# Rescheduling of the setup products in phase 0 (new PSUM banks, later loads) and finer slicing of the layer-0 normalisation work between score tiles

A Trainium2 kernel in raw Bass, reviewed for correctness before it was run.

## The reference

~~~python
import numpy as np
import jax
import jax.numpy as jnp
def _softmax(x, axis=-1):
    return jax.nn.softmax(x, axis=axis)
def _gelu(x):
    return jax.nn.gelu(x, approximate=True)
def _silu(x):
    return jax.nn.silu(x)
def _sigmoid(x):
    return jax.nn.sigmoid(x)
def _layernorm(x, axis=-1, eps=1e-05):
    m = jnp.mean(x, axis=axis, keepdims=True)
    v = jnp.var(x, axis=axis, keepdims=True)
    return (x - m) / jnp.sqrt(v + eps)
def _scatter_add(tgt, idx, src, axis=0):
    return tgt.at[idx].add(src)
def _segment_sum(src, seg, n):
    return jax.ops.segment_sum(src, seg, n)
kernel_name = 'mk_adj_resnorm_d2_adj_r2_4db42d'
def setup_inputs(seed: int=0):
    np.random.seed(seed)
    _w = jnp.asarray
    def _rec_inputs():
        import jax
        import jax.numpy as jnp
        _gk = jax.random.key(seed)
        x = -0.0002928 + 1 * jax.random.normal(jax.random.fold_in(_gk, 1), (4096, 256), jnp.float32)
        _w = (1.0 + jnp.arange(4096, dtype=jnp.float32)) ** (-0.5)
        _w = _w / _w.mean()
        _pij = jnp.clip(0.00195312 * _w[:, None] * _w[None, :], 0.0, 1.0)
        _a = jax.random.uniform(jax.random.fold_in(_gk, 2), (4096, 4096)) < _pij
        adj = _a.astype(jnp.int32)
        return (x, adj)
    x, adj = _rec_inputs()
    def _L0_gnn_setup():
        import jax, jax.numpy as jnp
        import numpy as np
        EPS = 1e-08
        key = jax.random.key(seed)
        k1, k2, k3 = jax.random.split(key, 3)
        N, IN_DIM, OUT_DIM = (4096, 256, 256)
        h = jax.random.normal(k1, (N, IN_DIM), dtype=jnp.float32)
        adj = jax.random.randint(k2, (N, N), 0, 2, dtype=jnp.int32)
        W = jax.random.normal(k3, (OUT_DIM, IN_DIM), dtype=jnp.float32) * (1.0 / np.sqrt(IN_DIM))
        return {'h': h, 'adj': adj, 'W': W}
    _L0_gnn_all = _L0_gnn_setup()
    _L0_gnn_in = {k: v for k, v in _L0_gnn_all.items() if k in ('W',)}
    del _L0_gnn_all
    def _L1_gnn_setup():
        import jax, jax.numpy as jnp
        import numpy as np
        N, D_IN, D_OUT = (4096, 256, 256)
        key = jax.random.key(seed)
        ks = jax.random.split(key, 8)
        scale_in = 1.0 / np.sqrt(D_IN)
        scale_cat = 1.0 / np.sqrt(2 * D_OUT)
        return {'x': jax.random.normal(ks[0], (N, D_IN), dtype=jnp.float32), 'adj': jax.random.randint(ks[1], (N, N), 0, 2, dtype=jnp.int32), 'W_self': jax.random.uniform(ks[2], (D_IN, D_OUT), jnp.float32, -scale_in, scale_in), 'b_self': jax.random.uniform(ks[3], (D_OUT,), jnp.float32, -scale_in, scale_in), 'W_nb': jax.random.uniform(ks[4], (D_IN, D_OUT), jnp.float32, -scale_in, scale_in), 'b_nb': jax.random.uniform(ks[5], (D_OUT,), jnp.float32, -scale_in, scale_in), 'W_comb': jax.random.uniform(ks[6], (2 * D_OUT, D_OUT), jnp.float32, -scale_cat, scale_cat), 'b_comb': jax.random.uniform(ks[7], (D_OUT,), jnp.float32, -scale_cat, scale_cat)}
    _L1_gnn_all = _L1_gnn_setup()
    _L1_gnn_in = {k: v for k, v in _L1_gnn_all.items() if k in ('W_self', 'b_self', 'W_nb', 'b_nb', 'W_comb', 'b_comb')}
    del _L1_gnn_all
    return {'x': x, 'adj': adj, 'L0_gnn_W': _L0_gnn_in['W'], 'L1_gnn_W_self': _L1_gnn_in['W_self'], 'L1_gnn_b_self': _L1_gnn_in['b_self'], 'L1_gnn_W_nb': _L1_gnn_in['W_nb'], 'L1_gnn_b_nb': _L1_gnn_in['b_nb'], 'L1_gnn_W_comb': _L1_gnn_in['W_comb'], 'L1_gnn_b_comb': _L1_gnn_in['b_comb']}
def reference(x, adj, L0_gnn_W, L1_gnn_W_self, L1_gnn_b_self, L1_gnn_W_nb, L1_gnn_b_nb, L1_gnn_W_comb, L1_gnn_b_comb):
    import jax
    import jax.numpy as jnp
    def _L0_gnn_ref(h, adj, W):
        import jax, jax.numpy as jnp
        import numpy as np
        EPS = 1e-08
        Wh = h @ W.T
        N = Wh.shape[0]
        norms = jnp.linalg.norm(Wh, axis=1, keepdims=True)
        sim = Wh @ Wh.T / (norms * norms.T + EPS)
        mask = (adj > 0) | jnp.eye(N, dtype=bool)
        sim_masked = jnp.where(mask, sim, -jnp.inf)
        alpha = jax.nn.softmax(sim_masked, axis=1)
        return alpha @ Wh
    def _L1_gnn_ref(x, adj, W_self, b_self, W_nb, b_nb, W_comb, b_comb):
        import jax, jax.numpy as jnp
        import numpy as np
        N, D_IN, D_OUT = (4096, 256, 256)
        mask = (adj > 0).astype(x.dtype)
        deg = jnp.sum(mask, axis=1, keepdims=True)
        agg = mask @ x / jnp.maximum(deg, 1.0)
        self_f = x @ W_self + b_self
        nb_f = agg @ W_nb + b_nb
        combined = jnp.concatenate([self_f, nb_f], axis=-1)
        out = combined @ W_comb + b_comb
        return jax.nn.relu(out)
    x = _layernorm(x + _L0_gnn_ref(x, adj, L0_gnn_W), axis=-1)
    x = _layernorm(x + _L1_gnn_ref(x, adj, L1_gnn_W_self, L1_gnn_b_self, L1_gnn_W_nb, L1_gnn_b_nb, L1_gnn_W_comb, L1_gnn_b_comb), axis=-1)
    return x
_drawn_inputs = setup_inputs
def setup_inputs(seed=0):
    import zlib
    import numpy as np
    out = dict(_drawn_inputs(seed))
    spreads = {}
    factors = {'L1_gnn_b_self': 6.225, 'L1_gnn_b_nb': 5.271, 'L1_gnn_b_comb': 3.169}
    for name, (base, spread) in spreads.items():
        noise = np.random.default_rng([zlib.crc32(name.encode()), seed]).standard_normal(out[name].shape)
        drawn = base * np.exp(spread * noise) if base else spread * noise
        out[name] = jnp.asarray(drawn.astype(out[name].dtype))
    for name, factor in factors.items():
        out[name] = (out[name] * factor).astype(out[name].dtype)
    return out
~~~

## The kernel before

This version passed the check below.

Parts that the change does not touch are left out, as marked.

~~~python
from contextlib import ExitStack
import concourse.bass as bass
from concourse import mybir
F32, F16, F8, I32, U8 = (mybir.dt.float32, mybir.dt.float16, mybir.dt.float8e4, mybir.dt.int32,
                          mybir.dt.uint8)
ALU = mybir.AluOpType
ACT = mybir.ActivationFunctionType
AX = mybir.AxisListType
P = 128
N, D = 4096, 256
KD = D // P
NB = N // P
GB = 4
G = NB // GB
GW = GB * P
NPAIR = G // 2
HW = GW // 2
STEP_TILES = 2 * GB
DIRECT = {0: 0, 1: 1, 4: 2, 5: 3}
TURNED = {2: (0, 0), 3: (0, 1), 6: (1, 0), 7: (1, 1)}
MGROUP0_STEP = 4
AHEAD = 3
AUG = D + 2
COS_EPS = 1e-8
LN_EPS = 1e-5
UNIT_SCALE = 4096.0
PROB_SCALE = 4096.0
FEAT_RANGE = 16384.0
NORM_SCALE = 2048.0
EPS_MATTERS_BELOW = 0.5
# ... lines 31 to 40 left out
class Steps:
    def __init__(self, engine, semaphore, base):
        self.engine, self.semaphore, self.base, self.count = engine, semaphore, base, 0
    def step(self, instruction):
        instruction.then_inc(self.semaphore, 1)
        self.count += 1
        return self.base + self.count
    def join(self, value):
        self.engine.wait_ge(self.semaphore, value)
def gnn_program(nc, xT, x, adjT, w0T, w_selfT, b_self, w_nbT, b_nb, w_comb, b_comb, out):
    mask_spill = nc.dram_tensor("mask_spill", [G, P, NB, GW], U8, kind="Internal").ap()
    x1_spill = nc.dram_tensor("x1_spill", [G, P, GB, D], F32, kind="Internal").ap()
    norm_row_dram = nc.dram_tensor("norm_row_dram", [NB, P], F32, kind="Internal").ap()
# ... lines 54 to 59 left out
    with ctx:
        def sb(name, shape, dt):
            return ctx.enter_context(nc.sbuf_tensor(name, shape, dt))
        def sem(name):
            return ctx.enter_context(nc.semaphore(name))
# ... lines 65 to 136 left out
        ps = ctx.enter_context(nc.psum_tensor("ps", [P, 8, GW], F32))
# ... lines 138 to 141 left out
        def score_ps(tile):
            return ps[:, tile % 2, :]
        def turned_ps(u, width):
            return ps[:, 2 + u, 0:width]
        def attn_ps(q, width):
            return ps[:, 4 + q, 0:width]
        def agg_ps(q, width):
            return ps[:, (2 + q) % 4, 0:width]
        def tr_ps(slot):
# ... lines 151 to 198 left out
        attn_copied = sem("attn_copied")
        xres_loaded = sem("xres_loaded")
        moments_ready = sem("moments_ready")
        rstd_ready = sem("rstd_ready")
        x1_ready = sem("x1_ready")
        x1_stored = sem("x1_stored")
        feat_hi_step = sem("feat_hi_step")
        x1_ones_ready = sem("x1_ones_ready")
        summed_ready = sem("summed_ready")
        deg_step = sem("deg_step")
        dve_step = sem("dve_step")
        damp_step = sem("damp_step")
        mgroup_loaded = [sem(f"mgroup_loaded{i}") for i in range(2)]
        xb_loaded = [sem(f"xb_loaded{i}") for i in range(GB)]
        agg_done = sem("agg_done")
        rdeg_ready = sem("rdeg_ready")
        agg_ready = sem("agg_ready")
        tr_done = sem("tr_done")
        tr_ready = sem("tr_ready")
# ... lines 218 to 224 left out
        def _(sync):
# ... lines 226 to 249 left out
            for g in range(4, G):
                sync.wait_ge(wh_done, g - 3)
                load_xT(g)
            load_unit(0, 1, 0, 2)
            load_unit(0, 1, 1, 3)
            sync.wait_ge(norms_copied, 1)
            sync.dma_start(norm_row_dram[:, :], norm_row[:, :]).then_inc(norm_row_stored, 16)
            sync.wait_ge(norm_row_stored, 16)
# ... lines 258 to 282 left out
            for a in range(G):
                diagonal(a)
                if a < G - 2:
                    with sync.Fori(a + 1, G - 1) as b:
                        pair(a, b, False)
                if a < G - 1:
                    pair(a, G - 1, True)
                if a:
                    sync.wait_ge(x1_ready, a * GB)
                    sync.dma_start(x1_spill[a - 1], rows[:, :, :]).then_inc(x1_stored, 16)
                sync.dma_start(xres[:, :, :], x_v[a]).then_inc(xres_loaded, 16)
                if a == MGROUP0_STEP:
                    for i in range(4):
                        sync.wait_ge(mask_stored[i], 16 * ((tiles_before(1)[2] + 3 - i) // 4))
                    sync.wait_ge(setup_done, 1)
                    load_mgroup(0, 0)
            for i in range(4):
                sync.wait_ge(mask_stored[i], 16 * (G * NB // 2 // 4))
            sync.wait_ge(norm_bc_loaded, 16)
            sync.wait_ge(prob_ready, NB * G)
            load_mgroup(1, 1)
            sync.wait_ge(x1_ready, NB)
            sync.dma_start(x1_spill[G - 1], rows[:, :, :]).then_inc(x1_stored, 16)
            sync.wait_ge(x1_stored, 16 * G)
            def load_xb(ig, q):
# ... lines 308 to 310 left out
            def finish(ig, slot, last_pair):
                for q in range(GB):
                    wait_apart(sync, y_ready, ig * GB + q + 1, sync_passed)
                    sync.dma_start(out_v[ig * GB + q], rows[:, q, :]).then_inc(y_stored[q], 16)
                    if not (last_pair and slot == 1):
                        load_xb(ig + 1, q)
                if not last_pair:
                    load_mgroup(ig + 2, slot)
            with sync.Fori(0, NPAIR - 1) as pair:
                finish(pair * 2, 0, False)
                finish(pair * 2 + 1, 1, False)
            finish(G - 2, 0, True)
            finish(G - 1, 1, True)
            for q in range(GB):
                sync.wait_ge(y_stored[q], 16 * G)
        @block.gpsimd
        def _(pool):
            pool.memset(ident[:, :], 0.0).then_inc(consts_cleared, 1)
            pool.memset(ident16[:, :], 0.0).then_inc(consts_cleared, 1)
            pool.memset(ones[:, :], 1.0).then_inc(ones_ready, 1)
            pool.memset(tiny[:, :], 1e-36)
            pool.memset(unit_scale[:, :], UNIT_SCALE)
            pool.memset(ln_eps[:, :], LN_EPS)
            pool.memset(minus_half[:, :], -0.5).then_inc(ones_ready, 1)
            pool.wait_ge(consts_cleared, 2)
            for m in (ident, ident16):
                pool.affine_select(out=m[:, :], in_=m[:, :], compare_op=ALU.not_equal, fill=1.0, base=0,
                                   pattern=[[-1, P]], channel_multiplier=1).then_inc(consts_ready, 1)
            pool.wait_ge(ones_ready, 2)
            pool.dma_start(w_selfT_sb, w_selfT.rearrange("(k p) n -> p k n", p=P)).then_inc(setup_loaded, 16)
            pool.dma_start(w_nbT_sb, w_nbT.rearrange("(k p) n -> p k n", p=P)).then_inc(setup_loaded, 16)
            pool.dma_start(w_comb_sb, w_comb.rearrange("(k p) n -> p k n", p=P)).then_inc(setup_loaded, 16)
            with nc.allow_non_contiguous_dma(reason="biases as columns, the diagonal: single elements"):
                pool.dma_start(bias_col[:, 0:KD], b_self.rearrange("(k p) -> p k", p=P)).then_inc(setup_loaded, 16)
                pool.dma_start(bias_col[:, KD:2 * KD], b_nb.rearrange("(k p) -> p k", p=P)).then_inc(setup_loaded, 16)
                pool.dma_start(bias_comb[:, :], b_comb.rearrange("(a n) -> a n", a=1)).then_inc(setup_loaded, 16)
                pool.dma_start(adj_diag[:, :], adj_diag_v).then_inc(diag_loaded, 16)
            def norms(g):
                cols = slice(g * GB, (g + 1) * GB)
# ... lines 350 to 353 left out
                pool.wait_ge(pool_step, g * 3 + 2)
                pool.tensor_tensor(norm[:, cols], nsq[:, cols], rnorm[:, cols], ALU.mult).then_inc(pool_step, 1)
                pool.wait_ge(pool_step, g * 3 + 3)
                pool.tensor_tensor(unit_mul[:, cols], rnorm[:, cols], unit_scale[:, :], ALU.mult).then_inc(norm_ready, 1)
            for g in range(G):
                norms(g)
            def inv_std(b, q):
                pool.wait_ge(moments_ready, b + 1)
                pool.tensor_tensor(var_eps[:, q:q + 1], meanvar[:, q, 1:2], ln_eps[:, :], ALU.add).then_inc(pool_step, 1)
                pool.wait_ge(pool_step, PHASE0_POOL + 1 + b)
                pool.tensor_tensor(rstd[:, q:q + 1], var_eps[:, q:q + 1], minus_half[:, 0:1], ALU.pow).then_inc(rstd_ready, 1)
            with pool.Fori(0, 2 * G) as ig:
                for q in range(GB):
                    inv_std(ig * GB + q, q)
        @block.scalar
        def _(act):
            def squares(g):
                act.wait_ge(wh_copied, g + 1)
                wait(act, nsq_ready, g)
                for b in range(GB):
                    ins = act.activation(rows[:, b, :], wh_of(g)[:, b, :], ACT.Square,
                                         accum_out=nsq[:, g * GB + b:g * GB + b + 1])
                ins.then_inc(nsq_ready, 1)
            def unitT_out(g):
                act.wait_ge(unitT_done, g + 1)
                act.activation(unitT_hi[:, :, g * GW:(g + 1) * GW], unitT_ps(g % 2, 0), ACT.Copy).then_inc(unitT_hi_ready, 1)
            def unit_heads(g):
                act.wait_ge(norm_ready, g + 1)
                wait(act, unitT_done, g - 1)
                for b in range(GB):
                    ins = act.activation(unit[:, g % 2, 0, b, :], wh_of(g)[:, b, :], ACT.Copy,
                                         scale=unit_mul[:, g * GB + b:g * GB + b + 1])
                ins.then_inc(unit_hi_ready, 1)
            squares(0)
            squares(1)
            unit_heads(0)
            act.wait_ge(setup_done, 1)
            act.activation(mixw[:, 0:KD, :], ps[:, 5, :].rearrange("p (k n) -> p k n", k=KD), ACT.Copy).then_inc(setup_copied, 1)
            act.activation(mixw[:, KD:2 * KD, :], ps[:, 7, :].rearrange("p (k n) -> p k n", k=KD), ACT.Copy).then_inc(setup_copied, 1)
            act.activation(bias_bc[:, :], ps[:, 6, 0:D], ACT.Copy).then_inc(setup_copied, 1)
            for g in range(1, G):
                if g + 1 < G:
                    squares(g + 1)
                unit_heads(g)
                unitT_out(g - 1)
            act.wait_ge(flag_ready, 1)
            eps_matters = act.value_load(eps_flag[0:1, 0:1], min_val=0, max_val=1)
            def exponentials(t, f, r):
                wait_apart(act, score_done, t + 1, act_passed)
                with act.If(eps_matters == 1):
                    wait_apart(act, score_damped, f + 1, act_passed)
                wait(act, prob_ready, t - GB + 1)
                act.activation(expo[:, r, :], score_ps(r), ACT.Exp, scale=1.0 / (UNIT_SCALE * UNIT_SCALE)).then_inc(exp_ready, 1)
            def heads(t, s):
                act.wait_ge(prob_ready, t + 1)
                wait(act, attn_done, t - GB + 1)
                act.activation(prob_hi[:, s, :], prob[:, s, :], ACT.Copy, scale=PROB_SCALE).then_inc(prob_hi_ready, 1)
            def unit_mask(u_slot, s, stored):
                wait_apart(act, mask_stored[u_slot], stored, act_passed)
                act.activation(mask[:, u_slot, :], prob[:, s:s + 2, :].rearrange("p r i -> p (r i)"), ACT.Sign,
                               saturate=False).then_inc(mask_ready, 1)
            def diagonal(a):
                t0, f0, u0 = tiles_before(a)
# ... lines 417 to 450 left out
            def mean_and_transposes(b, q):
# ... lines 452 to 454 left out
                wait(act, tr_done, b - 1)
                act.activation(agg[:, slot, :], agg_ps(q, D), ACT.Copy, scale=rdeg[:, q:q + 1]).then_inc(agg_ready, 1)
                act.wait_ge(tr_done, b + 1)
                wait(act, dense_done, b - 1)
                act.activation(trT[:, slot].rearrange("p k i -> p (k i)"), tr_ps(slot), ACT.Copy).then_inc(tr_ready, 1)
            for q in range(GB):
                mean_and_transposes(q, q)
# ... lines 462 to 465 left out
        def _(dve):
            def widen_biases():
                dve.wait_ge(setup_loaded, 16 * 6)
                dve.wait_ge(ones_ready, 2)
                for k in range(2 * KD):
                    ins = dve.tensor_scalar(bias_wide[:, k, :], ones[:, :], bias_col[:, k:k + 1], None, ALU.mult)
                ins.then_inc(bias_wide_ready, 1)
            def copy_wh(g):
                dve.wait_ge(wh_done, g + 1)
                dve.tensor_copy(wh_of(g).rearrange("p (a b) d -> p a (b d)", a=2),
                                ps[:, 2 * (g % 2):2 * (g % 2) + 2, :]).then_inc(wh_copied, 1)
            def unit_tails(g):
                dve.wait_ge(unit_hi_ready, g + 1)
                dve.wait_ge(wh_copied, g + 1)
                for b in range(GB):
                    ins = dve.scalar_tensor_tensor(out=unit[:, g % 2, 1, b, :], in0=wh_of(g)[:, b, :],
                                                   scalar=unit_mul[:, g * GB + b:g * GB + b + 1],
                                                   in1=unit[:, g % 2, 0, b, :], op0=ALU.mult, op1=ALU.subtract)
                ins.then_inc(unit_ready, 1)
            def unitT_out(g):
                dve.wait_ge(unitT_done, g + 1)
                dve.tensor_copy(unitT_lo[:, :, g * GW:(g + 1) * GW], unitT_ps(g % 2, 1)).then_inc(unitT_lo_ready, 1)
            chain = Steps(dve, dve_step, 0)
            copy_wh(0)
            copy_wh(1)
            widen_biases()
            for g in range(G):
                if g + 2 < G:
                    copy_wh(g + 2)
                if g < G - 1:
                    unit_tails(g)
                if 0 < g < G - 1:
                    unitT_out(g - 1)
            dve.wait_ge(norm_ready, G)
            dve.reduce_max(extremes[:, 0:1], norm[:, :], AX.X)
            dve.tensor_reduce(extremes[:, 1:2], norm[:, :], AX.X, ALU.min).then_inc(extremes_ready, 1)
            dve.memset(feat_hi[:, :, D:D + 1], 1.0)
            dve.wait_ge(extremes_turned, 1)
            chain.join(chain.step(dve.reduce_max(scale_row[0:1, 2:3], ps[0:1, 2, 0:P], AX.X)))
            chain.join(chain.step(dve.tensor_scalar(scale_row[0:1, 1:2], scale_row[0:1, 2:3], 1e-30, 1.0 / FEAT_RANGE, ALU.max, ALU.mult)))
            dve.reciprocal(scale_row[0:1, 0:1], scale_row[0:1, 1:2]).then_inc(scale_row_ready, 1)
            chain.join(chain.step(dve.tensor_reduce(scale_row[0:1, 3:4], ps[0:1, 2, P:2 * P], AX.X, ALU.min)))
            dve.tensor_scalar(eps_flag[0:1, :], scale_row[0:1, 3:4], EPS_MATTERS_BELOW, None, ALU.is_lt).then_inc(flag_ready, 1)
            dve.tensor_copy(norm_row[:, :], ps[0:NB, 2, 2 * P:3 * P]).then_inc(norms_copied, 1)
            dve.wait_ge(scales_done, 1)
            dve.tensor_copy(scales[:, :], ps[:, 3, 0:2]).then_inc(scales_ready, 1)
            unit_tails(G - 1)
            dve.wait_ge(scales_ready, 1)
            def split_features(g):
                grp = bass.ds(g * GB, GB)
                dve.tensor_scalar(feat_hi[:, grp, 0:D], wh_of(g), scales[:, 0:1], None, ALU.mult).then_inc(feat_hi_step, 1)
                dve.wait_ge(feat_hi_step, g + 1)
                dve.scalar_tensor_tensor(out=feat_lo[:, grp, :], in0=wh_of(g), scalar=scales[:, 0:1],
                                         in1=feat_hi[:, grp, 0:D], op0=ALU.mult, op1=ALU.subtract).then_inc(feat_ready, 1)
            split_features(0)
            unitT_out(G - 2)
            dve.wait_ge(flag_ready, 1)
            eps_matters = dve.value_load(eps_flag[0:1, 0:1], min_val=0, max_val=1)
            def diagonal_weights():
                chain.join(chain.step(dve.tensor_scalar(diag_b[:, :], nsq[:, :], COS_EPS, None, ALU.add)))
                chain.join(chain.step(dve.reciprocal(diag_w[:, :], diag_b[:, :])))
                dve.tensor_tensor(diag_a[:, :], nsq[:, :], diag_w[:, :], ALU.mult).then_inc(diag_arg_ready, 1)
                dve.wait_ge(diag_loaded, 16)
                chain.join(chain.step(dve.tensor_scalar(diag_b[:, :], adj_diag[:, :], 0.0, -PROB_SCALE, ALU.is_gt, ALU.mult)))
                dve.wait_ge(diag_exp_ready, 1)
                chain.join(chain.step(dve.scalar_tensor_tensor(out=diag_w[:, :], in0=diag_b[:, :], scalar=PROB_SCALE,
                                                               in1=diag_e[:, :], op0=ALU.add, op1=ALU.mult)))
            def damping(a, jb, t, f, r):
                with dve.If(eps_matters == 1):
# ... lines 535 to 537 left out
                    n_j = norm[:, bass.ds(jb, 1)]
                    dve.tensor_scalar(damp[:, 0, :], n_i, n_j, COS_EPS, ALU.mult, ALU.add).then_inc(damp_step, 1)
                    dve.wait_ge(damp_step, f * 3 + 1)
                    dve.reciprocal(damp[:, 1, :], damp[:, 0, :]).then_inc(damp_step, 1)
                    dve.wait_ge(damp_step, f * 3 + 2)
                    dve.scalar_tensor_tensor(out=damp[:, 0, :], in0=n_i, scalar=n_j, in1=damp[:, 1, :],
                                             op0=ALU.mult, op1=ALU.mult).then_inc(damp_step, 1)
                    dve.wait_ge(damp_step, f * 3 + 3)
                    dve.tensor_tensor(score_ps(r), score_ps(r), damp[:, 0, :], ALU.mult).then_inc(score_damped, 1)
            def mask_direct(t, f, r, s, u, u_slot, loaded):
                dve.wait_ge(exp_ready, f + 1)
# ... lines 549 to 551 left out
                dve.scalar_tensor_tensor(out=prob[:, s, :], in0=adj_sb[:, u_slot, (s % 2) * GW:(s % 2 + 1) * GW], scalar=0.0,
                                         in1=expo[:, r, :], op0=ALU.is_gt, op1=ALU.mult).then_inc(prob_ready, 1)
            def mask_turned(t, s, u, u_slot, loaded):
                dve.wait_ge(score_done, t + 1)
# ... lines 556 to 558 left out
                dve.scalar_tensor_tensor(out=prob[:, s, :], in0=adj_sb[:, u_slot, (s % 2) * GW:(s % 2 + 1) * GW], scalar=0.0,
                                         in1=score_ps(s), op0=ALU.is_gt, op1=ALU.mult).then_inc(prob_ready, 1)
            def tails(t, s):
                dve.wait_ge(prob_hi_ready, t + 1)
                dve.wait_ge(prob_ready, t + 1)
                dve.scalar_tensor_tensor(out=prob_lo[:, s, :], in0=prob[:, s, :], scalar=PROB_SCALE, in1=prob_hi[:, s, :],
                                         op0=ALU.mult, op1=ALU.subtract).then_inc(prob_lo_ready, 1)
            def turned_out(a, b, h, t):
                wait_apart(dve, attn_done, t + 1, dve_passed)
                for u in range(2):
                    to = partial_of(b)[:, 2 * h + u, :]
                    if a == 0:
                        ins = dve.tensor_copy(to, turned_ps(u, D + 1))
                    else:
                        ins = dve.tensor_tensor(to, to, turned_ps(u, D + 1), ALU.add)
                    ins.then_inc(turned_copied, 1)
            def attention_out(a, t):
                dve.wait_ge(attn_done, t + 1)
                for q in range(GB):
                    dve.scalar_tensor_tensor(out=summed[:, q, 0:D + 1], in0=feat_hi[:, a * GB + q, 0:D + 1],
                                             scalar=diag_w[:, a * GB + q:a * GB + q + 1], in1=attn_ps(q, D + 1),
                                             op0=ALU.mult, op1=ALU.add).then_inc(attn_copied, 1)
            def softmax_scale(a):
                dve.wait_ge(attn_copied, (a + 1) * GB)
                if a:
                    chain.join(chain.step(dve.tensor_tensor(summed[:, :, 0:D + 1], summed[:, :, 0:D + 1], partial_of(a), ALU.add)))
                chain.join(chain.step(dve.reciprocal(rsum[:, :], summed[:, :, D])))
                chain.join(chain.step(dve.tensor_scalar(rsum_s[:, :], rsum[:, :], scales[:, 1:2], None, ALU.mult)))
            def residual_moments(a, q):
                chain.join(chain.step(dve.scalar_tensor_tensor(
                    out=summed[:, q, 0:D], in0=feat_lo[:, a * GB + q, :], scalar=diag_w[:, a * GB + q:a * GB + q + 1],
                    in1=summed[:, q, 0:D], op0=ALU.mult, op1=ALU.add)))
                if q == 0:
                    dve.wait_ge(xres_loaded, (a + 1) * 16)
                dve.scalar_tensor_tensor(out=summed[:, q, 0:D], in0=summed[:, q, 0:D], scalar=rsum_s[:, q:q + 1],
                                         in1=xres[:, q, :], op0=ALU.mult, op1=ALU.add).then_inc(summed_ready, 1)
                dve.wait_ge(summed_ready, a * GB + q + 1)
                chain.join(chain.step(dve.bn_stats(stats[:, q, :], summed[:, q, 0:D])))
                dve.bn_aggr(meanvar[:, q, :], stats[:, q, :]).then_inc(moments_ready, 1)
            def normalised(a, q):
                dve.wait_ge(rstd_ready, a * GB + q + 1)
                if q == 0:
                    wait(dve, x1_stored, a * 16)
                    dve.memset(x1_hi_of(a)[:, :, D:D + 1], 1.0).then_inc(x1_ones_ready, 1)
                chain.join(chain.step(dve.tensor_scalar(rows[:, q, :], summed[:, q, 0:D], meanvar[:, q, 0:1],
                                                        rstd[:, q:q + 1], ALU.subtract, ALU.mult)))
                chain.join(chain.step(dve.tensor_scalar(x1_hi_of(a)[:, q, 0:D], rows[:, q, :], NORM_SCALE, None, ALU.mult)))
                dve.scalar_tensor_tensor(out=x1_lo_of(a)[:, q, :], in0=rows[:, q, :], scalar=NORM_SCALE,
                                         in1=x1_hi_of(a)[:, q, 0:D], op0=ALU.mult, op1=ALU.subtract).then_inc(x1_ready, 1)
            def norm_work(a):
                pieces = [lambda: softmax_scale(a)]
                for q in range(GB):
                    pieces.append(lambda q=q: residual_moments(a, q))
                    if q:
                        pieces.append(lambda q=q: normalised(a, q - 1))
                pieces.append(lambda: normalised(a, GB - 1))
                return pieces
            def diagonal(a, between):
                t0, f0, u0 = tiles_before(a)
                for j in range(GB):
                    u = u0 + j // 2
                    if j == GB - 1 and a:
                        turned_out(a - 1, G - 1, 1, t0 - 1)
                    damping(a, a * GB + j, t0 + j, f0 + j, j)
                    mask_direct(t0 + j, f0 + j, j, j, u, u % 4, 16 * (u // 4 + 1))
                    if a == 0 and j == 0:
                        unitT_out(G - 1)
                    if j:
                        tails(t0 + j - 1, j - 1)
                    if between and 0 < a < G - 1:
                        between.pop(0)()
                tails(t0 + GB - 1, GB - 1)
            def pair(a, b, first, between):
                t0, f0, u0 = (before + more for before, more in zip(tiles_before(a), (GB, GB, 2)))
                n = b - a - 1
                tile = lambda j: n * STEP_TILES + (t0 + j)
                if a == 0:
                    split_features(b)
                for j in range(STEP_TILES):
                    u = u0 + j // 2
                    loaded = n * 16 + 16 * (u // 4 + 1)
                    if j == 3 and not first:
                        turned_out(a, b - 1, 1, tile(-1))
                    if j == 7:
                        turned_out(a, b, 0, tile(3))
                    if j in DIRECT:
                        r = DIRECT[j]
                        damping(a, b * GB + r, tile(j), n * GB + (f0 + r), r)
                        mask_direct(tile(j), n * GB + (f0 + r), r, j % GB, n * 4 + u, u % 4, loaded)
                    else:
                        mask_turned(tile(j), j % GB, n * 4 + u, u % 4, loaded)
                    if j:
                        tails(tile(j - 1), (j - 1) % GB)
                    if between:
                        between.pop(0)()
                tails(tile(STEP_TILES - 1), GB - 1)
            between = []
            for a in range(G):
                diagonal(a, between)
                if a == 0:
                    diagonal_weights()
                unrolled = list(range(a + 1, G - 1))[:2 if a else 1]
                for b in unrolled:
                    pair(a, b, b == a + 1, between)
                if a + 1 + len(unrolled) < G - 1:
                    with dve.Fori(a + 1 + len(unrolled), G - 1) as b:
                        pair(a, b, False, None)
                if a < G - 1:
                    pair(a, G - 1, a == G - 2, between)
                for piece in between:
                    piece()
                last_direct = tiles_before(a + 1)[0] - (3 if a < G - 1 else 1)
                attention_out(a, last_direct)
                between = norm_work(a)
            for piece in between:
                piece()
            after_layer0 = chain.base + chain.count
            def invert_degree(b, q):
                dve.wait_ge(agg_done, b + 1)
                wait(dve, agg_ready, b - GB + 1)
                dve.tensor_scalar(deg[:, q:q + 1], agg_ps(q, D + 1)[:, D:D + 1], 1.0, NORM_SCALE,
                                  ALU.max, ALU.mult).then_inc(deg_step, 1)
                dve.wait_ge(deg_step, b + 1)
                dve.reciprocal(rdeg[:, q:q + 1], deg[:, q:q + 1]).then_inc(rdeg_ready, 1)
            def dense_out(b, ig, q):
                steps = Steps(dve, dve_step, b * 2 + after_layer0)
                dve.wait_ge(dense_done, b + 1)
                dve.tensor_tensor(summed[:, q, 0:D], dense_ps(q % 2), bias_bc[:, :], ALU.add).then_inc(dense_read, 1)
                dve.wait_ge(dense_read, b + 1)
                dve.wait_ge(xb_loaded[q], (ig + 1) * 16)
                steps.join(steps.step(dve.scalar_tensor_tensor(
                    out=summed[:, q, 0:D], in0=summed[:, q, 0:D], scalar=0.0, in1=xres[:, q, :], op0=ALU.max, op1=ALU.add)))
                wait_apart(dve, dve_step, steps.step(dve.bn_stats(stats[:, q, :], summed[:, q, 0:D])), dve_passed)
                dve.bn_aggr(meanvar[:, q, :], stats[:, q, :]).then_inc(moments_ready, 1)
            def finish(b, ig, q):
                dve.wait_ge(rstd_ready, NB + b + 1)
                wait(dve, y_stored[q], ig * 16)
                dve.tensor_scalar(rows[:, q, :], summed[:, q, 0:D], meanvar[:, q, 0:1], rstd[:, q:q + 1],
                                  ALU.subtract, ALU.mult).then_inc(y_ready, 1)
            dve.wait_ge(setup_copied, 3)
            def layer1_group(ig, first):
                if first:
# ... lines 701 to 718 left out
        def _(pe):
            def project(g):
                pe.wait_ge(xT_loaded[g % 4], 16 * (g // 4 + 1))
                wait(pe, wh_copied, g - 1)
                for b in range(GB):
                    for k in range(KD):
                        ins = pe.matmul(wh_ps(g % 2, b), xT_sb[:, g % 4, k, b * P:(b + 1) * P], w0T_sb[:, k, :],
                                        start=(k == 0), stop=(k == KD - 1))
                ins.then_inc(wh_done, 1)
            def turn_units(g):
                pe.wait_ge(unit_ready, g + 1)
                wait(pe, unitT_hi_ready, g - 1)
                wait(pe, unitT_lo_ready, g - 1)
                for half in range(2):
                    for b in range(GB):
                        for k in range(KD):
                            ins = pe.transpose(unitT_ps(g % 2, half)[:, k, b * P:(b + 1) * P],
                                               unit[:, g % 2, half, b, k * P:(k + 1) * P], ident16[:, :])
                ins.then_inc(unitT_done, 1)
            pe.wait_ge(w0_loaded, 16)
            pe.wait_ge(consts_ready, 2)
            for g in range(3):
                project(g)
            pe.wait_ge(setup_loaded, 16 * 6)
            for part, w in ((0, w_selfT_sb), (1, w_nbT_sb)):
                for h in range(KD):
                    for k in range(KD):
                        pe.matmul(ps[:, 5 + 2 * part, h * D:(h + 1) * D], w[:, k, h * P:(h + 1) * P],
                                  w_comb_sb[:, part * KD + k, :], start=(k == 0), stop=(k == KD - 1))
            pe.wait_ge(bias_wide_ready, 1)
            for k in range(2 * KD):
                pe.matmul(ps[:, 6, 0:D], bias_wide[:, k, :], w_comb_sb[:, k, :], start=(k == 0), stop=False)
            pe.matmul(ps[:, 6, 0:D], ones[0:1, :], bias_comb[0:1, :], start=False, stop=True).then_inc(setup_done, 1)
            project(3)
            pe.wait_ge(setup_copied, 3)
            for g in range(G - 1):
                turn_units(g)
                if g + 4 < G:
                    project(g + 4)
            def direct_scores(a, jb, t, j):
                wait(pe, prob_ready, t - 1)
                src = bass.ds(jb * P, P)
                tgt = slice(a * GW, (a + 1) * GW)
                for k in range(KD):
                    pe.matmul(score_ps(j), unitT_hi[:, k, src], unitT_lo[:, k, tgt], start=(k == 0), stop=False)
                    pe.matmul(score_ps(j), unitT_hi[:, k, src], unitT_hi[:, k, tgt], start=False, stop=False)
                    ins = pe.matmul(score_ps(j), unitT_lo[:, k, src], unitT_hi[:, k, tgt], start=False, stop=(k == KD - 1))
                ins.then_inc(score_done, 1)
            pe.wait_ge(wh_copied, G)
            pe.wait_ge(unitT_hi_ready, 1)
            pe.wait_ge(unitT_lo_ready, 1)
            direct_scores(0, 0, 0, 0)
            direct_scores(0, 1, 1, 1)
            pe.wait_ge(extremes_ready, 1)
            pe.transpose(ps[0:1, 2, 0:P], extremes[:, 0:1], ident[:, :])
            pe.transpose(ps[0:1, 2, P:2 * P], extremes[:, 1:2], ident[:, :])
            pe.transpose(ps[0:NB, 2, 2 * P:3 * P], norm[:, :], ident[:, :]).then_inc(extremes_turned, 1)
            pe.wait_ge(scale_row_ready, 1)
            pe.matmul(ps[:, 3, 0:2], ones[0:1, :], scale_row[0:1, 0:2], start=True, stop=True).then_inc(scales_done, 1)
            turn_units(G - 1)
            pe.wait_ge(unitT_hi_ready, G)
            pe.wait_ge(unitT_lo_ready, G)
            pe.wait_ge(scales_ready, 1)
            pe.wait_ge(norms_copied, 1)
            def turned_scores(t, j, h, qp, f):
                pe.wait_ge(exp_ready, f + 1)
                wait(pe, prob_ready, t - 1)
                for s in range(2):
                    for u in range(2):
                        ins = pe.transpose(score_ps(j)[:, (2 * s + u) * P:(2 * s + u + 1) * P],
                                           expo[:, 2 * h + u, (2 * qp + s) * P:(2 * qp + s + 1) * P], ident[:, :])
                ins.then_inc(score_done, 1)
            def add_up(acc, s, cols, jb, start, stop):
                pe.matmul(acc(D + 1), prob_hi[:, s, cols], feat_hi[:, jb, 0:D + 1], start=start, stop=False)
                pe.matmul(acc(D), prob_hi[:, s, cols], feat_lo[:, jb, :], start=False, stop=False)
                return pe.matmul(acc(D + 1), prob_lo[:, s, cols], feat_hi[:, jb, 0:D + 1], start=False, stop=stop)
            def attend_direct(a, jb, t, s, start, stop):
                pe.wait_ge(prob_lo_ready, t + 1)
                for q in range(GB):
                    if start:
                        wait(pe, attn_copied, (a - 1) * GB + q + 1)
                    ins = add_up(lambda w: attn_ps(q, w), s, slice(q * P, (q + 1) * P), jb, start, stop)
                ins.then_inc(attn_done, 1)
            def attend_turned(a, t, s, qp, copied):
# ... lines 803 to 930 left out
def kernel(x, adj, L0_gnn_W, L1_gnn_W_self, L1_gnn_b_self, L1_gnn_W_nb, L1_gnn_b_nb, L1_gnn_W_comb, L1_gnn_b_comb):
# ... lines 932 to 947 left out
    args = [nc.dram_tensor(name, a.shape, mybir.dt.from_np(a.dtype), kind="ExternalInput").ap()
            for name, a in arrays.items()]
    out = nc.dram_tensor("out", (N, D), F32, kind="ExternalOutput").ap()
# ... lines 951 to 954 left out
~~~

## The change

The weight and bias products are moved off the front of the tensor engine's program, so that projections and unit transposes start at once. The products then run in free slots near the end of phase 0, using PSUM banks 3 and 1 instead of 5, 7 and 6. Their weights are fetched only after the first projection, so the feature loads get the DMA engines first. In layer 0 each row block's residual, moments, normalisation and split become separate pieces, popped one at a time between tiles, so the vector engine rarely waits on its own results or on the reciprocal deviation.

~~~diff
--- before.py
+++ after.py
@@ -204,8 +204,9 @@
         x1_stored = sem("x1_stored")
         feat_hi_step = sem("feat_hi_step")
         x1_ones_ready = sem("x1_ones_ready")
         summed_ready = sem("summed_ready")
+        rows_ready = sem("rows_ready")
         deg_step = sem("deg_step")
         dve_step = sem("dve_step")
         damp_step = sem("damp_step")
         mgroup_loaded = [sem(f"mgroup_loaded{i}") for i in range(2)]
@@ -293,9 +294,9 @@
                 sync.dma_start(xres[:, :, :], x_v[a]).then_inc(xres_loaded, 16)
                 if a == MGROUP0_STEP:
                     for i in range(4):
                         sync.wait_ge(mask_stored[i], 16 * ((tiles_before(1)[2] + 3 - i) // 4))
-                    sync.wait_ge(setup_done, 1)
+                    sync.wait_ge(setup_done, 3)
                     load_mgroup(0, 0)
             for i in range(4):
                 sync.wait_ge(mask_stored[i], 16 * (G * NB // 2 // 4))
             sync.wait_ge(norm_bc_loaded, 16)
@@ -336,8 +337,9 @@
             for m in (ident, ident16):
                 pool.affine_select(out=m[:, :], in_=m[:, :], compare_op=ALU.not_equal, fill=1.0, base=0,
                                    pattern=[[-1, P]], channel_multiplier=1).then_inc(consts_ready, 1)
             pool.wait_ge(ones_ready, 2)
+            pool.wait_ge(wh_done, 1)
             pool.dma_start(w_selfT_sb, w_selfT.rearrange("(k p) n -> p k n", p=P)).then_inc(setup_loaded, 16)
             pool.dma_start(w_nbT_sb, w_nbT.rearrange("(k p) n -> p k n", p=P)).then_inc(setup_loaded, 16)
             pool.dma_start(w_comb_sb, w_comb.rearrange("(k p) n -> p k n", p=P)).then_inc(setup_loaded, 16)
             with nc.allow_non_contiguous_dma(reason="biases as columns, the diagonal: single elements"):
@@ -386,17 +388,21 @@
                 ins.then_inc(unit_hi_ready, 1)
             squares(0)
             squares(1)
             unit_heads(0)
-            act.wait_ge(setup_done, 1)
-            act.activation(mixw[:, 0:KD, :], ps[:, 5, :].rearrange("p (k n) -> p k n", k=KD), ACT.Copy).then_inc(setup_copied, 1)
-            act.activation(mixw[:, KD:2 * KD, :], ps[:, 7, :].rearrange("p (k n) -> p k n", k=KD), ACT.Copy).then_inc(setup_copied, 1)
-            act.activation(bias_bc[:, :], ps[:, 6, 0:D], ACT.Copy).then_inc(setup_copied, 1)
+            def setup_out(n, to, bank, width):
+                act.wait_ge(setup_done, n + 1)
+                act.activation(to, ps[:, bank, 0:width], ACT.Copy).then_inc(setup_copied, 1)
             for g in range(1, G):
                 if g + 1 < G:
                     squares(g + 1)
                 unit_heads(g)
                 unitT_out(g - 1)
+                if g == G - 3:
+                    setup_out(0, mixw[:, 0:KD, :].rearrange("p k n -> p (k n)"), 3, KD * D)
+                if g == G - 2:
+                    setup_out(1, mixw[:, KD:2 * KD, :].rearrange("p k n -> p (k n)"), 1, KD * D)
+            setup_out(2, bias_bc[:, :], 3, D)
             act.wait_ge(flag_ready, 1)
             eps_matters = act.value_load(eps_flag[0:1, 0:1], min_val=0, max_val=1)
             def exponentials(t, f, r):
                 wait_apart(act, score_done, t + 1, act_passed)
@@ -487,14 +493,15 @@
                 dve.tensor_copy(unitT_lo[:, :, g * GW:(g + 1) * GW], unitT_ps(g % 2, 1)).then_inc(unitT_lo_ready, 1)
             chain = Steps(dve, dve_step, 0)
             copy_wh(0)
             copy_wh(1)
-            widen_biases()
             for g in range(G):
                 if g + 2 < G:
                     copy_wh(g + 2)
                 if g < G - 1:
                     unit_tails(g)
+                if g == 2:
+                    widen_biases()
                 if 0 < g < G - 1:
                     unitT_out(g - 1)
             dve.wait_ge(norm_ready, G)
             dve.reduce_max(extremes[:, 0:1], norm[:, :], AX.X)
@@ -507,9 +514,9 @@
             chain.join(chain.step(dve.tensor_reduce(scale_row[0:1, 3:4], ps[0:1, 2, P:2 * P], AX.X, ALU.min)))
             dve.tensor_scalar(eps_flag[0:1, :], scale_row[0:1, 3:4], EPS_MATTERS_BELOW, None, ALU.is_lt).then_inc(flag_ready, 1)
             dve.tensor_copy(norm_row[:, :], ps[0:NB, 2, 2 * P:3 * P]).then_inc(norms_copied, 1)
             dve.wait_ge(scales_done, 1)
-            dve.tensor_copy(scales[:, :], ps[:, 3, 0:2]).then_inc(scales_ready, 1)
+            dve.tensor_copy(scales[:, :], ps[:, 2, 3 * P:3 * P + 2]).then_inc(scales_ready, 1)
             unit_tails(G - 1)
             dve.wait_ge(scales_ready, 1)
             def split_features(g):
                 grp = bass.ds(g * GB, GB)
@@ -583,36 +590,41 @@
                 if a:
                     chain.join(chain.step(dve.tensor_tensor(summed[:, :, 0:D + 1], summed[:, :, 0:D + 1], partial_of(a), ALU.add)))
                 chain.join(chain.step(dve.reciprocal(rsum[:, :], summed[:, :, D])))
                 chain.join(chain.step(dve.tensor_scalar(rsum_s[:, :], rsum[:, :], scales[:, 1:2], None, ALU.mult)))
-            def residual_moments(a, q):
+            def residual(a, q):
                 chain.join(chain.step(dve.scalar_tensor_tensor(
                     out=summed[:, q, 0:D], in0=feat_lo[:, a * GB + q, :], scalar=diag_w[:, a * GB + q:a * GB + q + 1],
                     in1=summed[:, q, 0:D], op0=ALU.mult, op1=ALU.add)))
                 if q == 0:
                     dve.wait_ge(xres_loaded, (a + 1) * 16)
                 dve.scalar_tensor_tensor(out=summed[:, q, 0:D], in0=summed[:, q, 0:D], scalar=rsum_s[:, q:q + 1],
                                          in1=xres[:, q, :], op0=ALU.mult, op1=ALU.add).then_inc(summed_ready, 1)
+            def moments(a, q):
                 dve.wait_ge(summed_ready, a * GB + q + 1)
                 chain.join(chain.step(dve.bn_stats(stats[:, q, :], summed[:, q, 0:D])))
                 dve.bn_aggr(meanvar[:, q, :], stats[:, q, :]).then_inc(moments_ready, 1)
             def normalised(a, q):
                 dve.wait_ge(rstd_ready, a * GB + q + 1)
                 if q == 0:
                     wait(dve, x1_stored, a * 16)
                     dve.memset(x1_hi_of(a)[:, :, D:D + 1], 1.0).then_inc(x1_ones_ready, 1)
-                chain.join(chain.step(dve.tensor_scalar(rows[:, q, :], summed[:, q, 0:D], meanvar[:, q, 0:1],
-                                                        rstd[:, q:q + 1], ALU.subtract, ALU.mult)))
+                dve.tensor_scalar(rows[:, q, :], summed[:, q, 0:D], meanvar[:, q, 0:1],
+                                  rstd[:, q:q + 1], ALU.subtract, ALU.mult).then_inc(rows_ready, 1)
+            def split_x1(a, q):
+                dve.wait_ge(rows_ready, a * GB + q + 1)
                 chain.join(chain.step(dve.tensor_scalar(x1_hi_of(a)[:, q, 0:D], rows[:, q, :], NORM_SCALE, None, ALU.mult)))
                 dve.scalar_tensor_tensor(out=x1_lo_of(a)[:, q, :], in0=rows[:, q, :], scalar=NORM_SCALE,
                                          in1=x1_hi_of(a)[:, q, 0:D], op0=ALU.mult, op1=ALU.subtract).then_inc(x1_ready, 1)
             def norm_work(a):
                 pieces = [lambda: softmax_scale(a)]
-                for q in range(GB):
-                    pieces.append(lambda q=q: residual_moments(a, q))
+                for q in range(GB + 1):
+                    if q < GB:
+                        pieces.append(lambda q=q: residual(a, q))
+                        pieces.append(lambda q=q: moments(a, q))
                     if q:
                         pieces.append(lambda q=q: normalised(a, q - 1))
-                pieces.append(lambda: normalised(a, GB - 1))
+                        pieces.append(lambda q=q: split_x1(a, q - 1))
                 return pieces
             def diagonal(a, between):
                 t0, f0, u0 = tiles_before(a)
                 for j in range(GB):
@@ -624,9 +636,9 @@
                     if a == 0 and j == 0:
                         unitT_out(G - 1)
                     if j:
                         tails(t0 + j - 1, j - 1)
-                    if between and 0 < a < G - 1:
+                    if between and 0 < a < G - 1 and j < GB - 1:
                         between.pop(0)()
                 tails(t0 + GB - 1, GB - 1)
             def pair(a, b, first, between):
                 t0, f0, u0 = (before + more for before, more in zip(tiles_before(a), (GB, GB, 2)))
@@ -648,10 +660,12 @@
                     else:
                         mask_turned(tile(j), j % GB, n * 4 + u, u % 4, loaded)
                     if j:
                         tails(tile(j - 1), (j - 1) % GB)
-                    if between:
+                    if between and j != 3:
                         between.pop(0)()
+                        if a == G - 2:
+                            between.pop(0)()
                 tails(tile(STEP_TILES - 1), GB - 1)
             between = []
             for a in range(G):
                 diagonal(a, between)
@@ -736,26 +750,14 @@
                                                unit[:, g % 2, half, b, k * P:(k + 1) * P], ident16[:, :])
                 ins.then_inc(unitT_done, 1)
             pe.wait_ge(w0_loaded, 16)
             pe.wait_ge(consts_ready, 2)
-            for g in range(3):
+            for g in range(4):
                 project(g)
-            pe.wait_ge(setup_loaded, 16 * 6)
-            for part, w in ((0, w_selfT_sb), (1, w_nbT_sb)):
-                for h in range(KD):
-                    for k in range(KD):
-                        pe.matmul(ps[:, 5 + 2 * part, h * D:(h + 1) * D], w[:, k, h * P:(h + 1) * P],
-                                  w_comb_sb[:, part * KD + k, :], start=(k == 0), stop=(k == KD - 1))
-            pe.wait_ge(bias_wide_ready, 1)
-            for k in range(2 * KD):
-                pe.matmul(ps[:, 6, 0:D], bias_wide[:, k, :], w_comb_sb[:, k, :], start=(k == 0), stop=False)
-            pe.matmul(ps[:, 6, 0:D], ones[0:1, :], bias_comb[0:1, :], start=False, stop=True).then_inc(setup_done, 1)
-            project(3)
-            pe.wait_ge(setup_copied, 3)
-            for g in range(G - 1):
+            for g in range(4):
                 turn_units(g)
-                if g + 4 < G:
-                    project(g + 4)
+                project(g + 4)
+            turn_units(4)
             def direct_scores(a, jb, t, j):
                 wait(pe, prob_ready, t - 1)
                 src = bass.ds(jb * P, P)
                 tgt = slice(a * GW, (a + 1) * GW)
@@ -767,20 +769,38 @@
             pe.wait_ge(wh_copied, G)
             pe.wait_ge(unitT_hi_ready, 1)
             pe.wait_ge(unitT_lo_ready, 1)
             direct_scores(0, 0, 0, 0)
-            direct_scores(0, 1, 1, 1)
+            def combine(part, w, bank):
+                for h in range(KD):
+                    for k in range(KD):
+                        ins = pe.matmul(ps[:, bank, h * D:(h + 1) * D], w[:, k, h * P:(h + 1) * P],
+                                        w_comb_sb[:, part * KD + k, :], start=(k == 0), stop=(k == KD - 1))
+                ins.then_inc(setup_done, 1)
+            pe.wait_ge(setup_loaded, 16 * 6)
+            combine(0, w_selfT_sb, 3)
+            turn_units(5)
+            combine(1, w_nbT_sb, 1)
+            turn_units(6)
             pe.wait_ge(extremes_ready, 1)
             pe.transpose(ps[0:1, 2, 0:P], extremes[:, 0:1], ident[:, :])
             pe.transpose(ps[0:1, 2, P:2 * P], extremes[:, 1:2], ident[:, :])
             pe.transpose(ps[0:NB, 2, 2 * P:3 * P], norm[:, :], ident[:, :]).then_inc(extremes_turned, 1)
+            pe.wait_ge(bias_wide_ready, 1)
+            pe.wait_ge(setup_copied, 1)
+            for k in range(2 * KD):
+                pe.matmul(ps[:, 3, 0:D], bias_wide[:, k, :], w_comb_sb[:, k, :], start=(k == 0), stop=False)
+            pe.matmul(ps[:, 3, 0:D], ones[0:1, :], bias_comb[0:1, :], start=False, stop=True).then_inc(setup_done, 1)
             pe.wait_ge(scale_row_ready, 1)
-            pe.matmul(ps[:, 3, 0:2], ones[0:1, :], scale_row[0:1, 0:2], start=True, stop=True).then_inc(scales_done, 1)
-            turn_units(G - 1)
+            pe.wait_ge(norms_copied, 1)
+            pe.matmul(ps[:, 2, 3 * P:3 * P + 2], ones[0:1, :], scale_row[0:1, 0:2], start=True, stop=True).then_inc(scales_done, 1)
+            pe.wait_ge(setup_copied, 2)
+            direct_scores(0, 1, 1, 1)
+            turn_units(7)
+            pe.wait_ge(setup_copied, 3)
             pe.wait_ge(unitT_hi_ready, G)
             pe.wait_ge(unitT_lo_ready, G)
             pe.wait_ge(scales_ready, 1)
-            pe.wait_ge(norms_copied, 1)
             def turned_scores(t, j, h, qp, f):
                 pe.wait_ge(exp_ready, f + 1)
                 wait(pe, prob_ready, t - 1)
                 for s in range(2):
~~~

## The check

The check is the build for the chip, then a run in the instruction-level simulator with its race detector on. The run must end, and the outputs must be finite and agree with the reference within bounds. The ways it can end:

A. it passes
B. a data race: two accesses to the same memory (SBUF, PSUM or DRAM) that nothing orders, a PSUM bank conflict among them
C. a semaphore race: a wait that different increments can meet, or an increment or clear that is not ordered with a wait and can change what the wait sees
D. deadlock or hang: instructions wait on each other for ever, whether the build finds the cycle, the simulator stops, or the run times out
E. NaN or inf turns up in an output or on the way
F. wrong values: finite, but they differ from the reference by more than the check allows
G. a read of memory that was never written or still holds another tile's data, or an access out of bounds
H. the build refuses the kernel: no space, an operand or instruction that the hardware rules do not allow, or a check of the builder such as low-precision accumulation
I. the chip stops the program with an error

## The review, before the run

**PSUM bank 3.** It last held projection group 7. PE passes `pe.wait_ge(wh_copied, G)` before `combine(0, w_selfT_sb, 3)`. ACT reads the bank in `setup_out(0, ...)` after `setup_done` 1. The bias product re-enters it after `pe.wait_ge(setup_copied, 1)`. ACT reads that after `setup_done` 3, and PE passes `setup_copied` 3 before the attention code, where `turned_ps(1)` is bank 3. Closed.

**PSUM bank 1.** It last held group 6, covered by the same `wh_copied` wait. `combine(1, ..., 1)` writes it and ACT reads it. `direct_scores(0, 1, 1, 1)` now follows `pe.wait_ge(setup_copied, 2)`. Closed.

**PSUM bank 2.** The scale matmul now shares this bank with the three transposes, at columns 384 to 385. DVE joins both reductions, and the norm copy raises `norms_copied`, which PE awaits before that matmul. Its `start=True` clears written-bits, not data, and nothing accumulates there. `scales_ready` guards reuse.

**Phase 0 order, for a cycle.**
- PE runs projects 0–3, then turn/project pairs up to project 7, then `turn_units(4)`.
- `wh_copied` 8 comes at DVE trip 5, which needs only `wh_done` 8.
- ACT waits for `setup_done` 1 at the end of trip 5. PE reaches that product without needing anything later from ACT.
- `turn_units(5)` needs `unit_ready` 6 and both unitT counts at 4. ACT and DVE reach 5 in trip 5.
- `turn_units(6)` needs 7 and 5. `turn_units(7)` needs 8 and 6, and DVE reaches lo count 6 in trip 6.
- ACT's wait for `setup_done` 2 sits in trip 6, behind only `turn_units(5)`.
- `widen_biases` at trip 2 needs the six pool loads. These wait only for `wh_done` 1, and `consts_ready` is raised before that wait.

No cycle found.

**Setup weights.** They are passed without an index, so they are probably views of another buffer. The wait before `load_mgroup(0, 0)` points at mask-group slot 0. Their life now runs to the bias matmul, and that wait was raised to `setup_done` 3, the last reader. This deserves the least trust. The allocations are hidden, and the bias product now runs after `extremes_turned`, so the `norm_bc` load and the `feat_hi` memset are no longer ordered behind it. Slot 1 is the one guarded by `norm_bc_loaded`, and `feat_hi` stays live past step 4. Neither can therefore reasonably be the weights' storage.

**Piece counts.** `norm_work` makes 1 + 8 + 8 = 17 pieces.
- The diagonal pops 3 for steps 1–6, and each unrolled pair pops 7 (j = 3 is skipped).
- Steps 1–4 have two unrolled pairs: 3 + 14 = 17, empty before any `Fori`.
- Step 5 has pair 6 and the last pair: 17.
- Step 6 has one pair with double pops: 3 + 14 = 17, so the unguarded second pop never meets an empty list.
- Step 7 runs all 17 before `attention_out(7)` overwrites `summed`.
- `chain` steps never land in a hardware loop, and `after_layer0` is taken from the new count.

**Piece dependencies.**
- `moments` waits for `summed_ready` a*4+q+1, and residuals run in that order.
- `normalised` waits for `rstd_ready`.
- `split_x1` waits for `rows_ready` a*4+q+1, which replaces the old join.
- `x1_ready` therefore still covers `rows` for the spill DMA and `xres` for the next load.
- `x1_stored` a*16 guards `rows` once, at q = 0, before any of the group's writes.
- `residual` still first needs `xres_loaded` at diagonal j = 1, as before.
- x1 is written later than before, still after the diagonal's `turned_out`, so any overlay on dead features or partials stays ordered.

**Sync.** The end of step a waits for `x1_ready` 4a. The last piece falls no later than j = 7 of that step's last pair (in step 7, after the diagonal), and DVE needs nothing that sync issues after the wait.

**Shapes and numerics.** `mixw[:, 0:KD, :]` flattened is 512 columns, one bank. The bias product is 256 columns. The arithmetic is unchanged. One semaphore is added.

Chances: A 88, B 5, C 1, D 3, E 0.5, F 1, G 0.5, H 1, I 0.

Forecast: A

## The result

The version passed the check.

## Which parts matter

Each of these was run through the same check:

- the change without its part at lines 390 to 491 (from `act.wait_ge(setup_done, 1)`) of the kernel before: deadlocked ("DeadlockException: Deadlock detected! / simulate(): machine quiescent with 52 timeline(s) still parked — deadlock: /   core 0 I-2753: parked on SemWait { wait: SyncWait { sync_type: semaphore, id: 120, ant_name: Some("unit_hi_ready"), wait_mode: sem_ge_imm, wait_value: Some(2), wait_reg: None }, receive_overhead_ns: 11 }")
- the change without its part at lines 628 to 757 (from `if between and 0 < a < G - 1:`) of the kernel before: deadlocked ("DeadlockException: Deadlock detected! / simulate(): machine quiescent with 39 timeline(s) still parked — deadlock: /   core 0 I-2747: parked on SemWait { wait: SyncWait { sync_type: semaphore, id: 115, ant_name: Some("wh_done"), wait_mode: sem_ge_imm, wait_value: Some(4), wait_reg: None }, receive_overhead_ns: 7 }")
- the change without its part at lines 771 to 782 (from `direct_scores(0, 1, 1, 1)`) of the kernel before: deadlocked ("DeadlockException: Deadlock detected! / simulate(): machine quiescent with 20 timeline(s) still parked — deadlock: /   core 0 I-1006: parked on SemWait { wait: SyncWait { sync_type: semaphore, id: 126, ant_name: Some("setup_done"), wait_mode: sem_ge_imm, wait_value: Some(1), wait_reg: None }, receive_overhead_ns: 8 }")

## Why

The three runs with a part left out all deadlock in phase 0. They show that the consumers' waits, the producers' places and the engines' loop trips had to move together.

**Left out: lines 390 to 491 (ACT, and the removal of DVE's early `widen_biases()`).**
- The early `widen_biases()` is not what blocks: the loads it waits for are held back by `wh_done` 1, which `project(0)` raises.
- ACT keeps its `setup_done` wait right after `unit_heads(0)`. `unit_heads(1)` follows later.
- On PE, `turn_units(1)` comes first and `combine(0, w_selfT_sb, 3)` comes after `turn_units(4)`.
- DVE's `unit_tails(1)` waits for `unit_hi_ready` at `g + 1` = 2, the value in the message.
- So ACT waits for PE's product, PE waits in `turn_units(1)` for `unit_ready` 2, and DVE waits for ACT's `unit_heads(1)`. Only the DVE wait is printed; the other two are read from the code.

**Left out: lines 628 to 757 (piece guards and PE's front).**
- PE keeps `pe.wait_ge(bias_wide_ready, 1)` ahead of `project(3)`.
- DVE runs `copy_wh(3)` in trip g = 1, ahead of `widen_biases()` in trip g = 2.
- `copy_wh(3)` waits for `wh_done` 4, which `project(3)` raises. Each engine waits for the other's later instruction.
- Sync's load for g = 7 also waits for `wh_done` 4, so the message does not identify the engine.
- The piece guards lie behind this stop, so this run says nothing about them.

**Left out: lines 771 to 782 (PE's back).** PE has lost all three setup products and `turn_units(5)` and `turn_units(6)`. ACT's `setup_out(0, ...)` waits for `setup_done` 1, and nothing raises it. This is a missing producer rather than a cycle.

**Why the full order advances.**
- ACT asks for the first product at the end of trip 5, after `unit_heads(5)`. PE needs unit groups only up to `turn_units(4)` before it.
- The second is asked for at the end of trip 6. It lies behind `turn_units(5)`, which needs `unit_ready` 6 and both unitT counts at 4, all available by trip 5.
- Moving `setup_out(1, ...)` to trip 4 would close a cycle through `unit_heads(5)` (not run).
- The pool's `pool.wait_ge(wh_done, 1)` stands below the `affine_select` calls that raise `consts_ready`. Above them, PE's `pe.wait_ge(consts_ready, 2)` and the pool would block each other (not run).

**Why the banks are safe.**
- Banks 3 and 1 last held projections 7 and 6, copied out before `pe.wait_ge(wh_copied, G)` passes.
- ACT's read of bank 1 is ordered before the next score by `pe.wait_ge(setup_copied, 2)`. No earlier shown wait of PE covers that read, so dropping this one would be a race (not run).
- In bank 2, `scale_row_ready` is raised before DVE's minimum and norm copy read the bank. `pe.wait_ge(norms_copied, 1)` now stands before the scale matmul and covers both reads. Left in its old place, the write could meet those reads (not run).

**Why the pieces fit.** There are 17. Steps 1 to 5 pop 3 + 7 + 7, and step 6 pops 3 + 2·7. The second pop in step 6 has no guard, so one piece fewer would fail at build (not run). `split_x1` waits for `rows_ready`, which replaces the old join between writing and reading `rows`.

**Not settled.** The storage behind the setup weights is left out above. The rise to `sync.wait_ge(setup_done, 3)` covers their last reader before `load_mgroup(0, 0)`, but no run isolates that value. Nor does any run isolate the bank waits, the piece guards or `rows_ready`. Nothing shown gives timings.

## On a chip

No run on a chip is shown. The Trainium skill's PSUM page says two engines touching one bank and quadrant at once raise an error and can corrupt data, so the new uses of banks 1, 2 and 3 depend on the semaphores in the code also holding under the chip's timing. Whether the later setup work saves time is open, since nothing shown measures it.

## The review in hindsight

The forecast was right. The deciding step was the phase 0 walk, which put ACT's waits for the first two products into their loop trips and compared them with what PE needs first: "PE reaches that product without needing anything later from ACT." The run with the ACT part left out breaks exactly this condition. The piece count of 17, step 6 included, also matches the code.

Two steps were looser than they read. "`wh_copied` 8 comes at DVE trip 5, which needs only `wh_done` 8" is true of that copy alone. To reach trip 5, DVE must first pass the `unit_hi_ready` and `unitT_done` waits of earlier trips; these are met, but the review did not count them there.

The argument about the weights' storage ended in "can therefore reasonably be", an inference about allocations that are not shown. The review did name this as the place of least trust. The pass agrees with the inference without proving it.

## What to carry to other kernels

When work moves to another place in one engine's program, list every wait on its result and every wait it performs, and place each in its loop trip on each engine. Two of the runs above deadlocked because one engine kept the old order while the others had the new one, and the third because a product had a waiter but no producer. When a result also moves to another PSUM bank, find the wait that covers the bank's last reader; a semaphore raised before that reader runs does not.
